# A change to a kernel

A Trainium2 kernel in raw Bass. Each change is traced through the code before it is run; then its result is given, and at the end why.

## The inputs

From the reference program:

~~~python
kernel_name = 'mk_gps_d1_gnn_r8_c4d255'
~~~

The reference program's inputs, by name, type and shape:

~~~text
x: float32 [6250, 256]
src: int32 [206250]
dst: int32 [206250]
edge_attr_16: float32 [206250, 16]
edge_attr_4: float32 [206250, 4]
L0_gnn_W_n: float32 [256, 256]
L0_gnn_attn_l: float32 [8, 32, 4]
L0_gnn_attn_r: float32 [8, 32, 4]
L0_gnn_attn_m: float32 [8, 16, 4]
L0_mix_Wqkv: float32 [256, 768]
L0_mix_Wout: float32 [256, 256]
L0_mix_gamma: float32 [256]
L0_ffn_Wr: float32 [256, 8]
L0_ffn_br: float32 [8]
L0_ffn_W1: float32 [8, 256, 256]
L0_ffn_b1: float32 [8, 256]
L0_ffn_g1: float32 [8, 256]
L0_ffn_be1: float32 [8, 256]
L0_ffn_m1: float32 [8, 256]
L0_ffn_v1: float32 [8, 256]
L0_ffn_W2: float32 [8, 256, 256]
L0_ffn_b2: float32 [8, 256]
L0_ffn_g2: float32 [8, 256]
L0_ffn_be2: float32 [8, 256]
L0_ffn_m2: float32 [8, 256]
L0_ffn_v2: float32 [8, 256]
L0_ffn_Wo: float32 [8, 256, 256]
L0_ffn_bo: float32 [8, 256]
~~~

## The kernel

This version passes the check below. Parts that the changes do not touch are left out, as marked.

~~~python
from contextlib import ExitStack
import concourse.bass as bass
from concourse import mybir
F32 = mybir.dt.float32
BF16 = mybir.dt.bfloat16
I32 = mybir.dt.int32
U16 = mybir.dt.uint16
F32R = mybir.dt.float32r
ALU = mybir.AluOpType
ACT = mybir.ActivationFunctionType
AX_X = mybir.AxisListType.X
RMAX = bass.bass_isa.ReduceOp.max
P = 128
N = 6250
NT = -(-N // P)
NP = NT * P
LAST = N - (NT - 1) * P
D = 256
KD = D // P
H = 8
DH = D // H
T = 4
HT = H * T
F = 16
E = 206250
C = 8
GE = C * P
G = -(-E // GE)
EP = G * GE
PAD_DST = 8191
V = G + NT - 1
VK = -(-V // P)
VP = VK * P
ROW = D + HT
HW = DH + 1
SUMS = H * HW + H
SLOTS = 4
EARLY = 6
NEG = -1.0e30
SLOPE = 0.2
THIRD = 1.0 / 3.0
FIRST = 6
LN_EPS = 1e-5
BN_EPS = 1e-3
SCALE = DH ** -0.5
X = 8
EL = EP // P
class Kit:
    def __init__(self, nc, ctx):
        self.nc, self.ctx = nc, ctx
    def sb(self, name, shape, dt=F32):
        return self.ctx.enter_context(self.nc.sbuf_tensor(name, shape, dt))
    def ps(self, name, shape, dt=F32):
        return self.ctx.enter_context(self.nc.psum_tensor(name, shape, dt))
    def sem(self, name):
        return self.ctx.enter_context(self.nc.semaphore(name))
def row_of(t, n=1):
    return bass.ds(t, n)
def settle(eng):
    eng.nop(nofuse=True)
def later(t):
    return not (isinstance(t, int) and t < 2)
def tiles(eng, *stages):
    def step(t, s):
        for body, lag in stages:
            if isinstance(t, int) and not 0 <= t - lag < NT:
                continue
            body(t - lag, (s + lag) % 2)
# ... lines 69 to 75 left out
def phase_nodes(nc, io, scr):
    with ExitStack() as ctx:
        kit = Kit(nc, ctx)
        sb, ps, sem = kit.sb, kit.ps, kit.sem
# ... lines 80 to 176 left out
        def _(sp):
            loads = [
# ... lines 179 to 181 left out
                (wout[:, :, :], io["Wout"].rearrange("(c p) n -> p c n", p=P)),
                (gamma[:, :], io["gamma"].rearrange("(a n) -> a n", a=1).broadcast_to([P, D])),
            ]
            for dst, src in loads:
                sp.dma_start(dst, src).then_inc(weights_in, 16)
            sp.wait_ge(zeroed, 1)
            for h in range(H):
                rows = slice(DH * (h % 4), DH * (h % 4) + DH)
                for side, name in enumerate(("attn_l", "attn_r")):
                    sp.dma_start(bd[rows, h // 4, HT * side + T * h:HT * side + T * h + T],
                                 io[name][h]).then_inc(blocks_in, 16)
            def load_x(t, s):
                if later(t):
                    sp.wait_ge(xn_ok, t - 1)
                sp.dma_start(xin[:, s, :], io["x"][row_of(t), :, :].rearrange("a p n -> (a p) n")) \
                    .then_inc(x_in[s], 16)
            tiles(sp, (load_x, 0))
            def reload(t, s):
                if later(t):
                    sp.wait_ge(mixf_ok, t - 1)
                sp.dma_start(xre[:, s, :], io["x"][row_of(t), :, :].rearrange("a p n -> (a p) n")) \
                    .then_inc(xre_in[s], 16)
# ... lines 204 to 216 left out
            def store_table(t, s):
                pool.wait_ge(trow_ok, t + 1)
                pool.wait_ge(er_ok, t + 1)
                pool.wait_ge(ident_ok, 2)
                pool.dma_start(scr["table"][row_of(t), :, :].rearrange("a p n -> (a p) n"),
                               trow[:, s, 0:ROW]).then_inc(table_out[s], 16)
                pool.dma_start(scr["er"][row_of(t), :, :].rearrange("a p n -> (a p) n"),
                               er3[:, s, :]).then_inc(table_out[s], 16)
# ... lines 225 to 227 left out
            def store_mix(t, s):
                pool.wait_ge(mixf_ok, t + 1)
                pool.wait_ge(ident_ok, 2)
                pool.dma_start(scr["xmix"][row_of(t), :, :].rearrange("a p n -> (a p) n"),
                               mixf[:, s, :]).then_inc(mix_out[s], 16)
# ... lines 233 to 238 left out
        def _(act):
# ... lines 240 to 243 left out
            def spread(t, s):
                act.wait_ge(var_ok, t + 1)
                act.activation(rstd[:, s, :], mv[:, s, 1:2], ACT.Sqrt, bias=eps[:, 0:1]).then_inc(std, 1)
            def turn(t, s):
                act.wait_ge(xnT_ps, t + 1)
                if later(t):
                    act.wait_ge(proj, t - 1)
                act.copy(xnT[:, s, :, :], ps_tr[s][:, :, :]).then_inc(xnT_ok, 1)
            def keep(t, s):
                act.wait_ge(proj, t + 1)
                if later(t):
                    act.wait_ge(er_ok, t - 1)
                    act.wait_ge(table_out[s], (t - s) * 16)
                act.copy(trow[:, s, :], ps_ft[s][:, 0:D + 2 * HT]).then_inc(trow_ok, 1)
                act.copy(qtile[:, row_of(t), :].rearrange("p a n -> p (a n)"),
                         ps_qk[s][:, 0:D]).then_inc(kept, 1)
                act.copy(ktile[:, row_of(t), :].rearrange("p a n -> p (a n)"),
                         ps_qk[s][:, D:2 * D]).then_inc(kept, 1)
                act.copy(vtile[:, row_of(t), :].rearrange("p a n -> p (a n)"),
                         ps_v[s][:, 0:D]).then_inc(kept, 1)
            tiles(act, (spread, 0), (turn, 1), (keep, 2))
            def exp_kq(t, s):
                act.wait_ge(ksub, t + 1)
                act.activation(kexp[:, s, :], kexp[:, s, :], ACT.Exp).then_inc(kexp_ok, 1)
                q = qtile[:, row_of(t), :].rearrange("p a n -> p (a n)")
                act.wait_ge(qsub, t + 1)
                act.activation(q, q, ACT.Exp).then_inc(qexp, 1)
            tiles(act, (exp_kq, 0))
            def turn_q(t, s):
                act.wait_ge(qT_ps, t + 1)
                if later(t):
                    act.wait_ge(out_mm, t - 1)
                act.copy(qT[:, s, :, :], ps_tr[s][:, :, :]).then_inc(qT_ok, 1)
            def deviate(t, s):
                act.wait_ge(ln_var, t + 1)
                act.activation(rstd[:, s, :], mv[:, s, 1:2], ACT.Sqrt, bias=eps[:, 0:1]).then_inc(ln_std, 1)
            tiles(act, (turn_q, 0), (deviate, 2))
        @block.vector
        def _(dve):
            def measure(t, s):
                dve.wait_ge(x_in[s], (t - s) * 8 + 16)
                dve.bn_stats(st[:, s, :], xin[:, s, :]).then_inc(stats, 1)
                dve.wait_ge(stats, t + 1)
                settle(dve)
                dve.bn_aggr(mv[:, s, :], st[:, s, :]).then_inc(var_ok, 1)
            def norm(t, s):
                dve.wait_ge(std, t + 1)
                dve.reciprocal(rstd[:, s, :], rstd[:, s, :]).then_inc(rstd_ok, 1)
                dve.wait_ge(rstd_ok, t + 1)
                if later(t):
                    dve.wait_ge(xnT_ps, t - 1)
                dve.tensor_scalar(xn[:, s, :], xin[:, s, :], mv[:, s, 0:1], rstd[:, s, 0:1],
                                  ALU.subtract, ALU.mult).then_inc(xn_ok, 1)
# ... lines 297 to 320 left out
            def shift(t, s):
                dve.wait_ge(kept, 3 * NT)
                if later(t):
                    dve.wait_ge(ctx_mm, t - 1)
                dve.tensor_tensor(kexp[:, s, :], ktile[:, row_of(t), :].rearrange("p a n -> p (a n)"),
                                  kmaxb[:, :], ALU.subtract).then_inc(ksub, 1)
                q = qtile[:, row_of(t), :].rearrange("p a (h d) -> p (a h) d", h=H)
                dve.tensor_reduce(qmax[:, s, :], q, AX_X, ALU.max).then_inc(qmax_ok, 1)
                dve.wait_ge(qmax_ok, t + 1)
                dve.tensor_tensor(q, q, qmax[:, s, :].unsqueeze(2).broadcast_to([P, H, DH]),
                                  ALU.subtract).then_inc(qsub, 1)
            def sum_q(t, s):
                dve.wait_ge(qexp, t + 1)
                settle(dve)
                dve.tensor_reduce(qsum[:, s, :], qtile[:, row_of(t), :].rearrange("p a (h d) -> p (a h) d", h=H),
                                  AX_X, ALU.add).then_inc(qsum_ok, 1)
                dve.wait_ge(qsum_ok, t + 1)
                dve.reciprocal(qrs[:, row_of(t), :].rearrange("p a h -> p (a h)"), qsum[:, s, :]).then_inc(qrec, 1)
# ... lines 339 to 342 left out
            for c in range(KD):
                for j in range(4):
                    r = slice(DH * j, DH * j + DH)
                    dve.tensor_copy(ctx_sb[r, c, DH * j:DH * j + DH],
                                    ps_ft[c][r, P * c + DH * j:P * c + DH * j + DH]).then_inc(ctx_c, 1)
                dve.reciprocal(rsum[:, c:c + 1], ps_ft[c][:, D:D + 1]).then_inc(rsum_ok, 1)
            dve.wait_ge(ctxT_ps, 1)
# ... lines 350 to 355 left out
            def soften(t, s):
                dve.wait_ge(qrec, NT)
                if later(t):
                    dve.wait_ge(qT_ps, t - 1)
                dve.tensor_tensor(qsm[:, s, :].rearrange("p (h d) -> p h d", h=H),
                                  qtile[:, row_of(t), :].rearrange("p a (h d) -> p (a h) d", h=H),
                                  qrs[:, row_of(t), :].rearrange("p a h -> p (a h)").unsqueeze(2)
                                  .broadcast_to([P, H, DH]), ALU.mult).then_inc(qsm_ok, 1)
            def measure_out(t, s):
                dve.wait_ge(out_mm, t + 1)
                dve.bn_stats(st[:, s, :], ps_v[s][:, 0:D]).then_inc(ln_st, 1)
                dve.wait_ge(ln_st, t + 1)
                settle(dve)
                dve.bn_aggr(mv[:, s, :], st[:, s, :]).then_inc(ln_var, 1)
# ... lines 370 to 394 left out
            def turn(t, s):
                pe.wait_ge(xn_ok, t + 1)
                if later(t):
                    pe.wait_ge(xnT_ok, t - 1)
                for k in range(KD):
                    last = pe.transpose(ps_tr[s][:, k, :], xn[:, s, k * P:k * P + P], ident[:, :])
                last.then_inc(xnT_ps, 1)
# ... lines 402 to 419 left out
            def context(t, s, start, stop):
                pe.wait_ge(kexp_ok, t + 1)
                for c in range(KD):
                    pe.matmul(ps_ft[c][:, 0:D], kexp[:, s, c * P:c * P + P],
                              vtile[:, row_of(t), :].rearrange("p a n -> p (a n)"),
                              start=start, stop=stop, skip_group_check=True)
                for c in range(KD):
                    last = pe.matmul(ps_ft[c][:, D:D + 1], kexp[:, s, c * P:c * P + P],
                                     real[:, row_of(t)], start=False, stop=stop, skip_group_check=True)
                last.then_inc(ctx_mm, 1)
# ... lines 430 to 444 left out
            def turn_q(t, s):
                pe.wait_ge(qsm_ok, t + 1)
                if later(t):
                    pe.wait_ge(qT_ok, t - 1)
                for k in range(KD):
                    last = pe.transpose(ps_tr[s][:, k, :], qsm[:, s, k * P:k * P + P], ident[:, :])
                last.then_inc(qT_ps, 1)
            def attend(t, s):
                pe.wait_ge(qT_ok, t + 1)
                if later(t):
                    pe.wait_ge(ln_n, t - 1)
                for k in range(KD):
                    last = pe.matmul(ps_v[s][:, 0:D], qT[:, s, k, :], mixw[:, k, :],
                                     start=(k == 0), stop=(k == KD - 1))
                last.then_inc(out_mm, 1)
            tiles(pe, (turn_q, 0), (attend, 1))
def phase_edge_tables(nc, io, scr):
    with ExitStack() as ctx:
        kit = Kit(nc, ctx)
        sb, sem = kit.sb, kit.sem
# ... lines 465 to 491 left out
        def _(sp):
            for dst, name in ((d_em, "dst_em"), (dn_em, "dst_next_em"), (d_lin, "dst_lin"), (dp_lin, "dst_prev_lin")):
                sp.dma_start(dst[:, :], io[name].rearrange("(p n) -> p n", p=P)).then_inc(loaded, 16)
            sp.dma_start(gf[:, :], io["group_first"].rearrange("(a n) -> a n", a=1).broadcast_to([P, G - 1])) \
                .then_inc(loaded, 16)
            sp.wait_ge(dm_ok, 1)
# ... lines 498 to 514 left out
        def _(pool):
            pool.iota(gidx[:, :], pattern=[[1, G - 1]], base=1, channel_multiplier=0).then_inc(iotas, 1)
            pool.iota(vcol[:, :], pattern=[[P, VK]], base=0, channel_multiplier=1).then_inc(iotas, 1)
        @block.vector
        def _(dve):
# ... lines 520 to 523 left out
            dve.wait_ge(step, 1)
            dve.tensor_scalar(pen[:, :], same[:, :], NEG, None, ALU.mult).then_inc(pen_ok, 1)
            dve.tensor_single_scalar(gt[:, :], gf[:, :], 7, ALU.arith_shift_right).then_inc(step, 1)
            dve.wait_ge(iotas, 2)
# ... lines 528 to 539 left out
def phase_edges(nc, io, scr):
    with ExitStack() as ctx:
        kit = Kit(nc, ctx)
        sb, ps, sem = kit.sb, kit.ps, kit.sem
# ... lines 544 to 549 left out
        pcol_i = sb("pcol_i", [P, 1], I32)
        pcol = sb("pcol", [P, 1])
        ident = sb("ident2", [P, P])
        bdm = sb("bdm", [C * F, C * HT])
        idx = sb("idx", [P, SLOTS, C], I32)
        a4 = sb("a4", [P, SLOTS, C * T])
        a16 = sb("a16", [C * F, SLOTS, P])
        dme = sb("dme", [P, SLOTS, C])
        d16r = sb("d16r", [P, SLOTS, GE], U16)
        penr = sb("penr", [H, SLOTS, GE + 1], BF16)
        er3 = sb("er3e", [P, SLOTS, 3 * HT], BF16)
        gat = sb("gat", [P, SLOTS, C, ROW])
        ohT = sb("ohT", [P, 2, GE], BF16)
        identb = sb("identb", [P, P], BF16)
        oh = sb("oh", [P, SLOTS, C, P])
        zm = sb("zm", [P, 2, C * HT])
        lg = sb("lg", [P, 2, C * H])
        e = sb("e", [P, 2, C * H])
        runf = sb("runf", [H, 2, GE])
        runm = sb("runm", [H, 2, GE])
        dlt = sb("dlt", [P, 2, C * H])
        msg = sb("msg", [P, 2, C, SUMS])
        acc = sb("acc", [P, 2, SUMS])
        absn = sb("absn", [P, 2, H])
        mm = sb("mm", [P, 2, 2, H])
        dd = sb("dd", [P, 2, 2, H])
        sc = sb("sc", [P, 2, 2, H])
        tmp = sb("tmp", [P, 2, H * HW])
        ps_z = [ps(f"ps_z{i}", [P, 512]) for i in range(2)]
        ps_e = ps("ps_e", [P, 1024])
        ps_m = ps("ps_m", [P, 512])
        ps_o = ps("ps_o", [P, C, P], BF16)
        ps_s = [ps(f"ps_s{i}", [P, 512]) for i in range(2)]
        tables_in = sem("g_tables_in")
        blocks_in = sem("g_blocks_in")
        pool_step = sem("g_pool_step")
        zeroed = sem("g_zeroed")
        pool_ok = sem("g_pool_ok")
        setup = sem("g_setup")
        setup_ok = sem("g_setup_ok")
        in_ = [sem(f"g_in{i}") for i in range(SLOTS)]
        gathered = [sem(f"g_gathered{i}") for i in range(SLOTS)]
        ohT_ok = sem("g_ohT_ok")
        oh_ps = sem("g_oh_ps")
        oh_ok = sem("g_oh_ok")
        z_mm = sem("g_z_mm")
        zm_ok = sem("g_zm_ok")
        lg_ok = sem("g_lg_ok")
        e_ok = sem("g_e_ok")
        eT_ps = sem("g_eT_ps")
        runf_ok = sem("g_runf_ok")
        runm_ok = sem("g_runm_ok")
        m_ps = sem("g_m_ps")
        dlt_ok = sem("g_dlt_ok")
        mend_ok = sem("g_mend_ok")
        p_ok = sem("g_p_ok")
        msg_ok = sem("g_msg_ok")
        sums = sem("g_sums")
        small = sem("g_small")
        dd_ok = sem("g_dd_ok")
        sc_ok = sem("g_sc_ok")
        max_ok = sem("g_max_ok")
        scaled = sem("g_scaled")
        acc_ok = sem("g_acc_ok")
        acc_out = [sem(f"g_acc_out{i}") for i in range(2)]
        LOADS = 7
        block = ctx.enter_context(nc.Block())
        def visits(eng, step):
            for v in range(FIRST):
                step(v, v % SLOTS)
            with eng.Fori(0, (V - FIRST) // SLOTS - 1) as k:
                for u in range(SLOTS):
                    step(k * SLOTS + (FIRST + u), (FIRST + u) % SLOTS)
            for v in range(V - SLOTS, V):
                step(v, v % SLOTS)
        @block.sync
        def _(sp):
            sp.dma_start(vg[:, :], scr["visit_group"].rearrange("(a n) -> a n", a=1)).then_inc(tables_in, 16)
            sp.dma_start(vt[:, :], scr["visit_tile"].rearrange("(a n) -> a n", a=1)).then_inc(tables_in, 16)
            sp.dma_start(tvb[:, 1:VP + 1], scr["visit_tile_f"].rearrange("(a n) -> a n", a=1)
                         .broadcast_to([P, VP])).then_inc(tables_in, 16)
            sp.wait_ge(zeroed, 1)
            for c in range(C):
# ... lines 633 to 635 left out
            def loads(g, t, s, before):
                before()
                sp.dma_start(idx[:, s, :], io["src"][row_of(g), :, :].rearrange("a p c -> (a p) c")).then_inc(in_[s], 16)
                sp.dma_start(a4[:, s, :], io["a4"][row_of(g), :, :].rearrange("a p c -> (a p) c")).then_inc(in_[s], 16)
                sp.dma_start(a16[:, s, :], io["a16"][row_of(g), :, :].rearrange("a p c -> (a p) c")).then_inc(in_[s], 16)
                sp.dma_start(dme[:, s, :], scr["dm"][row_of(g), :, :].rearrange("a p c -> (a p) c")).then_inc(in_[s], 16)
                sp.dma_start(d16r[:, s, :], scr["dst16"].rearrange("(g n) -> g n", n=GE)[row_of(g), :]
                             .broadcast_to([P, GE])).then_inc(in_[s], 16)
                sp.dma_start(penr[:, s, :], scr["pen"][row_of(g * GE, GE + 1)].rearrange("(a n) -> a n", a=1)
                             .broadcast_to([H, GE + 1])).then_inc(in_[s], 16)
                sp.dma_start(er3[:, s, :], scr["er"][row_of(t), :, :].rearrange("a p c -> (a p) c")).then_inc(in_[s], 16)
            def store(t, v, before):
                before()
                sp.dma_start(scr["acc"][row_of(t), :, :].rearrange("a p c -> (a p) c"),
                             acc[:, v, :]).then_inc(acc_out[v], 16)
            def of_visit(table, v, most):
                return sp.value_load(table[0:1, row_of(v)], min_val=0, max_val=most)
            for v in range(SLOTS):
                loads(of_visit(vg, v, G - 1), of_visit(vt, v, NT - 1), v, lambda: None)
            def step(v, s):
                g = of_visit(vg, v + SLOTS, G - 1)
                t = of_visit(vt, v + SLOTS, NT - 1)
                storing = not (isinstance(v, int) and v < 2)
                if storing:
                    t_before = of_visit(vt, v - 2, NT - 1)
                def slot_free():
                    sp.wait_ge(msg_ok, v + 1)
                    sp.wait_ge(z_mm, v + 1)
                    settle(sp)
                def summed():
                    sp.wait_ge(acc_ok, v - 1)
                    settle(sp)
                    if not (isinstance(v, int) and v == 2):
                        sp.wait_ge(acc_out[(s + 1) % 2], (v - 2 + (0 if s % 2 == 0 else 1)) * 8)
                    settle(sp)
                if storing:
                    store(t_before, s % 2, summed)
                loads(g, t, s, slot_free)
# ... lines 674 to 678 left out
            for v in range(V - SLOTS - 2, V):
                t_now = of_visit(vt, v, NT - 1)
                sp.wait_ge(acc_ok, v + 1)
                sp.wait_ge(acc_out[(v + 1) % 2], 16 * ((v + 1) // 2))
                sp.dma_start(scr["acc"][row_of(t_now), :, :].rearrange("a p c -> (a p) c"),
                             acc[:, v % 2, :]).then_inc(acc_out[v % 2], 16)
            sp.wait_ge(acc_out[0], 16 * (V // 2))
            sp.wait_ge(acc_out[1], 16 * (V // 2))
# ... lines 687 to 693 left out
                               base=0, pattern=[[-1, P]], channel_multiplier=1).then_inc(pool_ok, 1)
            pool.wait_ge(pool_ok, 2)
            pool.tensor_copy(identb[:, :], ident[:, :]).then_inc(pool_ok, 1)
            def gather(v, s):
                pool.wait_ge(in_[s], (v - s) * (4 * LOADS) + 16 * LOADS)
                pool.wait_ge(pool_ok, 3)
                settle(pool)
                for c in range(C):
                    pool.indirect_dma_start(
                        out=gat[:, s, c, :], out_offset=None, in_=scr["table_rows"],
                        in_offset=bass.IndirectOffsetOnAxis(ap=idx[:, s, c:c + 1], axis=0),
                    ).then_inc(gathered[s], 16)
            visits(pool, gather)
        @block.scalar
        def _(act):
            def weights(v, s):
                b = s % 2
                act.wait_ge(dlt_ok, v + 1)
                act.activation(msg[:, b, :, 0:H * HW].rearrange("p c (h w) -> p c h w", w=HW)[:, :, :, DH],
                               dlt[:, b, :].rearrange("p (c h) -> p c h", h=H), ACT.Exp,
                               scale=THIRD).then_inc(p_ok, 1)
            def one_hot(v, s):
                act.wait_ge(oh_ps, v + 1)
                if not (isinstance(v, int) and v < SLOTS):
                    act.wait_ge(sums, v - (SLOTS - 1))
                act.copy(oh[:, s, :, :], ps_o[:, 0:C, :]).then_inc(oh_ok, 1)
            def rescale(v, s):
                b, o = s % 2, (s + 1) % 2
                act.wait_ge(dd_ok, v + 1)
                act.activation(sc[:, b, :, :], dd[:, b, :, :], ACT.Exp, scale=THIRD).then_inc(sc_ok, 1)
                act.wait_ge(sc_ok, v + 1)
                for h in range(H):
                    cols = slice(h * HW, h * HW + HW)
                    act.mul(tmp[:, b, cols], ps_s[b][:, cols], sc[:, b, 1, h:h + 1]).then_inc(scaled, 1)
                    act.mul(acc[:, b, cols], acc[:, o, cols], sc[:, b, 0, h:h + 1]).then_inc(scaled, 1)
            one_hot(0, 0)
            def step(v, s):
                if not (isinstance(v, int) and v == V - 1):
                    one_hot(v + 1, (s + 1) % SLOTS)
                if not (isinstance(v, int) and v < 2):
                    rescale(v - 2, (s - 2) % SLOTS)
                weights(v, s)
            visits(act, step)
            rescale(V - 2, (V - 2) % SLOTS)
            rescale(V - 1, (V - 1) % SLOTS)
        @block.vector
        def _(dve):
            dve.memset(acc[:, :, :], 0.0).then_inc(setup, 1)
            dve.memset(tvb[:, 0:1], -1.0).then_inc(setup, 1)
            dve.wait_ge(pool_ok, 3)
            dve.wait_ge(tables_in, 48)
            dve.tensor_copy(pcol[:, :], pcol_i[:, :]).then_inc(setup, 1)
# ... lines 746 to 749 left out
            dve.wait_ge(setup, 6)
            dve.tensor_scalar(fresh[:, :], fresh[:, :], 2.0 * NEG, None, ALU.mult).then_inc(setup_ok, 1)
            dve.wait_ge(setup_ok, 1)
            def select(v, s):
                b = s % 2
                dve.wait_ge(in_[s], (v - s) * (4 * LOADS) + 16 * LOADS)
                if not (isinstance(v, int) and v < 2):
                    dve.wait_ge(oh_ps, v - 1)
                dve.tensor_scalar(ohT[:, b, :], d16r[:, s, :], nodeid[:, row_of(v)], None,
                                  ALU.is_equal).then_inc(ohT_ok, 1)
            select(0, 0)
            select(1, 1)
            def step(v, s):
                number = isinstance(v, int)
                b, o = s % 2, (s + 1) % 2
                merging = not (number and v < 2)
                w, ps_w = v - 2, (s - 2) % SLOTS % 2
                assert ps_w == b
                mrg = ps_s[b][:, 0:H * HW].rearrange("p (h w) -> p h w", w=HW)
                dve.wait_ge(z_mm, v + 1)
                dve.tensor_tensor(
                    zm[:, b, :].rearrange("p (c h t) -> p c h t", c=C, h=H),
                    ps_z[b][:, 0:C * HT].rearrange("p (c h t) -> p c h t", c=C, h=H),
                    a4[:, s, :].rearrange("p (c t) -> p c t", c=C).unsqueeze(2).broadcast_to([P, C, H, T]),
                    ALU.mult).then_inc(zm_ok, 1)
                if merging:
                    dve.wait_ge(sums, w + 1)
                    dve.tensor_scalar(absn[:, b, :], mrg[:, :, DH], 0.5, NEG, ALU.is_lt,
                                      ALU.mult).then_inc(small, 1)
                    dve.tensor_scalar(mm[:, b, 0, :], acc[:, o, H * HW:SUMS], fresh[:, row_of(w)], None,
                                      ALU.add).then_inc(small, 1)
                dve.wait_ge(zm_ok, v + 1)
                dve.tensor_reduce(lg[:, b, :], zm[:, b, :].rearrange("p (q t) -> p q t", t=T),
                                  AX_X, ALU.add).then_inc(lg_ok, 1)
                if merging:
                    dve.wait_ge(small, w * 3 + 2)
                    dve.tensor_tensor(mm[:, b, 1, :], ps_s[b][:, H * HW:SUMS], absn[:, b, :],
                                      ALU.add).then_inc(small, 1)
                dve.wait_ge(lg_ok, v + 1)
                dve.scalar_tensor_tensor(e[:, b, :], lg[:, b, :], SLOPE, lg[:, b, :], ALU.mult,
                                         ALU.max).then_inc(e_ok, 1)
                if merging:
                    dve.wait_ge(small, w * 3 + 3)
                    if not (number and v < 4):
                        dve.wait_ge(acc_out[b], (w - b) * 8)
                    dve.tensor_tensor(acc[:, b, H * HW:SUMS], mm[:, b, 0, :], mm[:, b, 1, :],
                                      ALU.max).then_inc(max_ok, 1)
                if not (number and v == 0):
                    messages(v - 1, (s - 1) % SLOTS)
                if merging:
                    dve.wait_ge(max_ok, w + 1)
                    below_new_maximum(b)
                dve.wait_ge(eT_ps, v + 1)
                if not (number and v < 2):
                    dve.wait_ge(m_ps, v - 1)
                dve.tensor_tensor_scan(runf[:, b, :], penr[:, s, 0:GE], ps_e[0:H, 0:GE], NEG,
                                       ALU.add, ALU.max).then_inc(runf_ok, 1)
                dve.wait_ge(runf_ok, v + 1)
                dve.tensor_tensor_scan(runm[:, b, ::-1], penr[:, s, GE:0:-1], runf[:, b, ::-1], NEG,
                                       ALU.add, ALU.max).then_inc(runm_ok, 1)
                if not (number and v >= V - 2):
                    select(v + 2, (s + 2) % SLOTS)
                dve.wait_ge(m_ps, v + 1)
                if merging:
                    dve.wait_ge(sums, v - 1)
                dve.tensor_tensor(dlt[:, b, :], e[:, b, :], ps_m[:, 0:C * H], ALU.subtract).then_inc(dlt_ok, 1)
                dve.tensor_tensor(msg[:, b, :, H * HW:SUMS],
                                  ps_m[:, 0:C * H].rearrange("p (c h) -> p c h", c=C),
                                  dme[:, s, :].unsqueeze(2).broadcast_to([P, C, H]),
                                  ALU.mult).then_inc(mend_ok, 1)
                if merging:
                    join(w, s)
            def messages(v, s):
                dve.wait_ge(p_ok, v + 1)
                dve.wait_ge(gathered[s], (v - s) * (4 * C) + 16 * C)
                m4 = msg[:, s % 2, :, 0:H * HW].rearrange("p c (h w) -> p c h w", w=HW)
                dve.tensor_tensor(m4[:, :, :, 0:DH],
                                  gat[:, s, :, 0:D].rearrange("p c (h d) -> p c h d", h=H),
                                  m4[:, :, :, DH:HW].broadcast_to([P, C, H, DH]),
                                  ALU.mult).then_inc(msg_ok, 1)
            def below_new_maximum(b):
                dve.tensor_tensor(dd[:, b, :, :], mm[:, b, :, :],
                                  acc[:, b, H * HW:SUMS].unsqueeze(1).broadcast_to([P, 2, H]),
                                  ALU.subtract).then_inc(dd_ok, 1)
            def join(v, s):
                b = s % 2
                dve.wait_ge(scaled, v * (2 * H) + 2 * H)
                dve.tensor_tensor(acc[:, b, 0:H * HW], acc[:, b, 0:H * HW], tmp[:, b, :],
                                  ALU.add).then_inc(acc_ok, 1)
            def merge_alone(v, s):
                b, o = s % 2, (s + 1) % 2
                dve.wait_ge(sums, v + 1)
                dve.tensor_scalar(absn[:, b, :], ps_s[b][:, 0:H * HW].rearrange("p (h w) -> p h w", w=HW)[:, :, DH],
                                  0.5, NEG, ALU.is_lt, ALU.mult).then_inc(small, 1)
                dve.tensor_scalar(mm[:, b, 0, :], acc[:, o, H * HW:SUMS], fresh[:, row_of(v)], None,
                                  ALU.add).then_inc(small, 1)
                dve.wait_ge(small, v * 3 + 2)
                dve.tensor_tensor(mm[:, b, 1, :], ps_s[b][:, H * HW:SUMS], absn[:, b, :],
                                  ALU.add).then_inc(small, 1)
                dve.wait_ge(small, v * 3 + 3)
                dve.wait_ge(acc_out[b], (v - b) * 8)
                dve.tensor_tensor(acc[:, b, H * HW:SUMS], mm[:, b, 0, :], mm[:, b, 1, :], ALU.max).then_inc(max_ok, 1)
                dve.wait_ge(max_ok, v + 1)
                below_new_maximum(b)
                join(v, s)
            visits(dve, step)
# ... lines 856 to 859 left out
        def _(pe):
# ... lines 861 to 871 left out
                    for part in range(3):
                        pe.matmul(ps_z[b][:, c * HT:(c + 1) * HT], ohT[:, b, c * P:(c + 1) * P],
                                  er3[:, s, part * HT:(part + 1) * HT], start=False,
                                  stop=False, skip_group_check=True)
                if not (isinstance(v, int) and v < 1):
                    pe.wait_ge(oh_ok, v)
                settle(pe)
                for c in range(C):
                    last = pe.transpose(ps_o[:, c, :], ohT[:, b, c * P:(c + 1) * P], identb[:, :])
                last.then_inc(oh_ps, 1)
            def source_terms(v, s):
                pe.wait_ge(gathered[s], (v - s) * (4 * C) + 16 * C)
                pe.matmul(ps_z[s % 2][:, 0:C * HT].rearrange("p (c n) -> p c n", c=C), ident[:, :],
                          gat[:, s, :, D:ROW], start=False, stop=True, skip_group_check=True).then_inc(z_mm, 1)
            def turn_logits(v, s):
                b = s % 2
                pe.wait_ge(e_ok, v + 1)
                if not (isinstance(v, int) and v < 1):
                    pe.wait_ge(runf_ok, v)
                for c in range(C):
                    last = pe.transpose(ps_e[0:H, c * P:(c + 1) * P], e[:, b, c * H:(c + 1) * H], ident[:, :])
                last.then_inc(eT_ps, 1)
            def turn_maxima(v, s):
                b = s % 2
                pe.wait_ge(runm_ok, v + 1)
                if not (isinstance(v, int) and v < 1):
                    pe.wait_ge(mend_ok, v)
                settle(pe)
                for c in range(C):
                    last = pe.transpose(ps_m[:, c * H:(c + 1) * H], runm[0:H, b, c * P:(c + 1) * P],
                                        ident[0:H, 0:H])
                last.then_inc(m_ps, 1)
            def segment_sums(v, s, chunks):
                b = s % 2
                if chunks[0] == 0:
                    pe.wait_ge(msg_ok, v + 1)
                    pe.wait_ge(mend_ok, v + 1)
                    pe.wait_ge(oh_ok, v + 1)
                    if not (isinstance(v, int) and v < 2):
                        pe.wait_ge(acc_ok, v - 1)
                for c in chunks:
                    last = pe.matmul(ps_s[b][:, 0:SUMS], oh[:, s, c, :], msg[:, b, c, :],
                                     start=(c == 0), stop=(c == C - 1), skip_group_check=True)
                if c == C - 1:
                    last.then_inc(sums, 1)
            edge_terms(0, 0)
            source_terms(0, 0)
            def step(v, s):
                more = not (isinstance(v, int) and v == V - 1)
                if more:
                    edge_terms(v + 1, (s + 1) % SLOTS)
                turn_logits(v, s)
                if not (isinstance(v, int) and v == 0):
                    segment_sums(v - 1, (s - 1) % SLOTS, range(0, EARLY))
                turn_maxima(v, s)
                if more:
                    source_terms(v + 1, (s + 1) % SLOTS)
                if not (isinstance(v, int) and v == 0):
                    segment_sums(v - 1, (s - 1) % SLOTS, range(EARLY, C))
            visits(pe, step)
            segment_sums(V - 1, (V - 1) % SLOTS, range(C))
def phase_ffn(nc, io, scr):
    B = 4
    NB = -(-NT // B)
    with ExitStack() as ctx:
        kit = Kit(nc, ctx)
        sb, ps, sem = kit.sb, kit.ps, kit.sem
# ... lines 939 to 944 left out
        bn = sb("bn", [P, 10, X * KD])
        sc = sb("fsc", [P, 2, X * KD])
        sh = sb("fsh", [P, 2, X * KD])
        ident = sb("ident3", [P, P])
# ... lines 949 to 1023 left out
        def halves(n):
            return -(-n // 2)
        FULL = NT // B
# ... lines 1027 to 1054 left out
        def _(sp):
            sp.dma_start(bn[:, :, :], io["bn"].rearrange("p (k n) -> p k n", k=10)).then_inc(bn_in, 16)
            sp.dma_start(wr[:, :, :], io["Wr"].rearrange("(c p) n -> p c n", p=P)).then_inc(weights_in, 16)
            sp.dma_start(brb[:, :], io["br"].rearrange("(a n) -> a n", a=1).broadcast_to([P, X])).then_inc(weights_in, 16)
            sp.dma_start(bo[:, :], io["bo"]).then_inc(weights_in, 16)
            def load(b, n):
                if not (isinstance(b, int) and b == 0):
                    sp.wait_ge(x2_ok, b)
                sp.dma_start(am[:, 0:n, :], scr["acc"][row_of(b * B, n), :, :].rearrange("a p c -> p a c")).then_inc(in_, 16)
                sp.dma_start(xm[:, 0:n, :], scr["xmix"][row_of(b * B, n), :, :].rearrange("a p c -> p a c")).then_inc(in_, 16)
            def load_weights(x):
                if x >= 2:
                    sp.wait_ge(w_parts, 3 * (x - 1))
                for i, name in enumerate(("W1", "W2", "Wo")):
                    sp.dma_start(w_raw[:, x % 2, i, :, :],
                                 io[name][x].rearrange("(c p) n -> p c n", p=P)).then_inc(w_in[x % 2], 16)
# ... lines 1071 to 1087 left out
            def store(b, s, n):
                pool.wait_ge(y_ok, b * (2 * X) + X * halves(n))
                pool.wait_ge(pool_ok, 3)
                if n == B:
                    pool.dma_start(io["out"][row_of(b * (B * P), B * P), :].rearrange("(a p) c -> p a c", p=P),
                                   y[:, s, :, :]).then_inc(y_out[s], 16)
                else:
                    pool.dma_start(io["out"][N - LAST:N, :], y[0:LAST, s, 0, :]).then_inc(y_out[s], 16)
# ... lines 1096 to 1104 left out
        def _(act):
            act.wait_ge(bn_in, 16)
            act.wait_ge(pool_ok, 3)
            for layer in range(2):
                act.activation(sc[:, layer, :], bn[:, 5 * layer + 4, :], ACT.Sqrt, bias=eps[:, 1:2]).then_inc(bn_sd, 1)
            act.wait_ge(bn_ok, 2)
            def prepare(b, s, n, x):
                if x == 1:
                    act.wait_ge(mv_ok, b + 1)
                    act.activation(sd[:, 0:n], mv[:, 0:n, 1], ACT.Sqrt, bias=eps[:, 0:1]).then_inc(sd_ok, 1)
                elif x == 2:
                    act.wait_ge(xnT_ps, b + 1)
                    act.copy(xnT[:, :, 0:n * P], ps_t[:, :, 0:n * P]).then_inc(xnT_ok, 1)
                elif x == 5:
                    act.wait_ge(ls_ok, b + 1)
                    act.activation(lo[:, 0:n, :], lo[:, 0:n, :], ACT.Exp).then_inc(le_ok, 1)
            def relu(b, n, x, layer, hid, raw):
                for m in range(KD):
                    act.activation(hid[:, m, 0:n * P], ps_h[2 * layer + m][:, 0:n * P], ACT.Relu,
                                   bias=sh[:, layer, x * KD + m:x * KD + m + 1],
                                   scale=sc[:, layer, x * KD + m:x * KD + m + 1]).then_inc(raw, 1)
            def up(b, s, n, x):
                act.wait_ge(h1_ps, b * X + (x + 1))
                if not (isinstance(b, int) and b == 0 and x == 0):
                    act.wait_ge(h1_ok, b * X + x)
                relu(b, n, x, 0, h1, h1_raw)
            def middle(b, s, n, x):
                act.wait_ge(h2_ps, b * X + (x + 1))
                if not (isinstance(b, int) and b == 0 and x == 0):
                    act.wait_ge(h2_ok, b * X + x)
                relu(b, n, x, 1, h2, h2_raw)
            blocks(act, prepare, up, middle, lambda b, s, n, x: None)
        @block.vector
        def _(dve):
            dve.wait_ge(bn_sd, 2)
            dve.reciprocal(sc[:, :, :], sc[:, :, :]).then_inc(bn_step, 1)
            for layer in range(2):
                dve.tensor_tensor(sh[:, layer, :], bn[:, 5 * layer, :], bn[:, 5 * layer + 3, :],
                                  ALU.subtract).then_inc(bn_step, 1)
            dve.wait_ge(bn_step, 3)
            for layer in range(2):
                dve.tensor_tensor(sc[:, layer, :], sc[:, layer, :], bn[:, 5 * layer + 1, :], ALU.mult).then_inc(bn_step, 1)
            dve.wait_ge(bn_step, 5)
            dve.tensor_tensor(sh[:, :, :], sh[:, :, :], sc[:, :, :], ALU.mult).then_inc(bn_step, 1)
            dve.wait_ge(bn_step, 6)
            for layer in range(2):
                dve.tensor_tensor(sh[:, layer, :], sh[:, layer, :], bn[:, 5 * layer + 2, :], ALU.add).then_inc(bn_ok, 1)
            dve.wait_ge(weights_in, 16 * 3)
            def split(hi, lo, whole, top, of, parts):
                dve.tensor_copy(hi, whole).then_inc(top, 1)
                dve.wait_ge(top, of)
                dve.tensor_tensor(lo, whole, hi.bitcast(F32), ALU.subtract).then_inc(parts, 1)
            def split_weights(x):
                dve.wait_ge(w_in[x % 2], 48 * (x // 2 + 1))
                for i in range(3):
                    split(w_hi[i][:, x, :, :], w_lo[i][:, x, :, :], w_raw[:, x % 2, i, :, :], w_top, 3 * x + i + 1, w_parts)
            def prepare(b, s, n, x):
                heads = am[:, 0:n, 0:H * HW].rearrange("p a (h w) -> p a h w", w=HW)
                if x == 0:
                    dve.wait_ge(in_, b * 32 + 32)
                    dve.tensor_scalar(rs[:, 0:n, :], heads[:, :, :, DH], 1e-30, None, ALU.max).then_inc(r0, 1)
                    dve.wait_ge(r0, b + 1)
                    dve.reciprocal(rs[:, 0:n, :], rs[:, 0:n, :]).then_inc(r1, 1)
                    dve.wait_ge(r1, b + 1)
                    for a in range(n):
                        dve.tensor_tensor(x2[:, s, a, :].rearrange("p (h d) -> p h d", h=H), heads[:, a, :, 0:DH],
                                          rs[:, a, :].unsqueeze(2).broadcast_to([P, H, DH]), ALU.mult).then_inc(v_ok, 1)
                    dve.wait_ge(v_ok, b * B + n)
                    dve.tensor_tensor(x2[:, s, 0:n, :], x2[:, s, 0:n, :], xm[:, 0:n, :], ALU.add).then_inc(x2_ok, 1)
# ... lines 1174 to 1191 left out
                elif x == 4:
                    dve.wait_ge(rt_ps, b + 1)
                    dve.tensor_tensor(lo[:, 0:n, :], ps_t[:, 0, 0:n * X].rearrange("p (a x) -> p a x", x=X),
                                      brb[:, :].unsqueeze(1).broadcast_to([P, n, X]), ALU.add).then_inc(lo_ok, 1)
                    dve.wait_ge(lo_ok, b + 1)
                    dve.tensor_reduce(lm[:, 0:n], lo[:, 0:n, :], AX_X, ALU.max).then_inc(lm_ok, 1)
                    dve.wait_ge(lm_ok, b + 1)
                    dve.tensor_tensor(lo[:, 0:n, :], lo[:, 0:n, :], lm[:, 0:n].unsqueeze(2).broadcast_to([P, n, X]),
                                      ALU.subtract).then_inc(ls_ok, 1)
                    split(xnT_hi[:, s, :, 0:n * P], xnT_lo[:, s, :, 0:n * P], xnT[:, :, 0:n * P], xnT_top, b + 1, xnT_parts)
                elif x == 5:
# ... lines 1203 to 1206 left out
                    dve.wait_ge(lrec_ok, b + 1)
                    dve.tensor_tensor(w[:, s, 0:n, :], lo[:, 0:n, :], lm[:, 0:n].unsqueeze(2).broadcast_to([P, n, X]),
                                      ALU.mult).then_inc(w_ok, 1)
                elif x == 6:
# ... lines 1211 to 1217 left out
            def up(b, s, n, x):
                dve.wait_ge(h1_raw, b * (2 * X) + (2 * x + 2))
                if not (isinstance(b, int) and b == 0 and x < 2):
                    dve.wait_ge(h2_ps, b * X + (x - 1))
                split(h1_hi[:, x % 2, :, 0:n * P], h1_lo[:, x % 2, :, 0:n * P], h1[:, :, 0:n * P],
                      h1_top, b * X + (x + 1), h1_ok)
            def middle(b, s, n, x):
                dve.wait_ge(h2_raw, b * (2 * X) + (2 * x + 2))
                if not (isinstance(b, int) and b == 0 and x < 2):
                    if x < 2:
                        dve.wait_ge(y_ps, b * (2 * X) + (2 * x - 2))
                    else:
                        dve.wait_ge(y_ps, b * (2 * X) + (x - 1) * halves(n))
                split(h2_hi[:, x % 2, :, 0:n * P], h2_lo[:, x % 2, :, 0:n * P], h2[:, :, 0:n * P],
                      h2_top, b * X + (x + 1), h2_ok)
                if isinstance(b, int) and b == 0 and x + 2 < X:
                    split_weights(x + 2)
            def down(b, s, n, x):
                for half in range(halves(n)):
                    dve.wait_ge(y_ps, b * (2 * X) + (x * halves(n) + half + 1))
                    if x == 0:
                        dve.wait_ge(y0_ok, b + 1)
                    else:
                        dve.wait_ge(y_ok, b * (2 * X) + ((x - 1) * halves(n) + half + 1))
                    for a in range(2 * half, min(2 * half + 2, n)):
                        ins = dve.scalar_tensor_tensor(y[:, s, a, :], ps_y[:, a, :], w[:, s, a, x:x + 1],
                                                       y[:, s, a, :], ALU.mult, ALU.add)
                    ins.then_inc(y_ok, 1)
            blocks(dve, prepare, up, middle, down)
        @block.tensor
        def _(pe):
# ... lines 1249 to 1277 left out
            def in_parts(out, a_hi, a_lo, b_hi, b_lo, start, stop):
                pe.matmul(out, a_hi, b_hi, start=start, stop=False)
                pe.matmul(out, a_hi, b_lo, start=False, stop=False)
                return pe.matmul(out, a_lo, b_hi, start=False, stop=stop)
            def layer(done, src_hi, src_lo, i, x, n):
                for m in range(KD):
                    for k in range(KD):
                        cols = slice(m * P, (m + 1) * P)
                        last = in_parts(ps_h[2 * i + m][:, 0:n * P], w_hi[i][:, x, k, cols], w_lo[i][:, x, k, cols],
                                        src_hi[:, k, 0:n * P], src_lo[:, k, 0:n * P], k == 0, k == KD - 1)
                last.then_inc(done, 1)
            def up(b, s, n, x):
                if isinstance(b, int) and b == 0:
                    pe.wait_ge(w_parts, 3 * x + 1)
                if not (isinstance(b, int) and b == 0 and x == 0):
                    pe.wait_ge(h1_raw, b * (2 * X) + 2 * x)
                pe.wait_ge(xnT_parts, b + 1)
                layer(h1_ps, xnT_hi[:, s, :, :], xnT_lo[:, s, :, :], 0, x, n)
            def middle(b, s, n, x):
                if isinstance(b, int) and b == 0:
                    pe.wait_ge(w_parts, 3 * x + 2)
                pe.wait_ge(h1_ok, b * X + (x + 1))
                if not (isinstance(b, int) and b == 0 and x == 0):
                    pe.wait_ge(h2_raw, b * (2 * X) + 2 * x)
                layer(h2_ps, h1_hi[:, x % 2, :, :], h1_lo[:, x % 2, :, :], 1, x, n)
# ... lines 1303 to 1318 left out
INPUTS = {
    "x": ((NT, P, D), F32), "W_n": ((D, D), F32), "W_nT": ((D, D), F32),
    "attn_l": ((H, DH, T), F32), "attn_r": ((H, DH, T), F32), "attn_m": ((H, F, T), F32),
    "Wqkv": ((D, 3 * D), F32), "Wout": ((D, D), F32), "gamma": ((D,), F32),
    "src": ((G, P, C), I32), "a4": ((G, P, C * T), F32), "a16": ((G, C * F, P), F32),
# ... lines 1324 to 1328 left out
SCRATCH = {
    "table": ((NT, P, ROW), F32), "er": ((NT, P, 3 * HT), BF16), "xmix": ((NT, P, D), F32),
    "dm": ((G, P, C), F32), "dst16": ((EP,), U16), "pen": ((EP + 1,), BF16),
    "visit_group": ((VP,), I32), "visit_tile": ((VP,), I32), "visit_tile_f": ((VP,), F32),
    "acc": ((NT, P, SUMS), F32),
}
def build(nc):
    io = {n: nc.dram_tensor(f"in_{n}", s, dt, kind="ExternalInput").ap() for n, (s, dt) in INPUTS.items()}
    io["out"] = nc.dram_tensor("out", (N, D), F32, kind="ExternalOutput").ap()
    scr = {n: nc.dram_tensor(f"scratch_{n}", s, dt).ap() for n, (s, dt) in SCRATCH.items()}
    scr["table_rows"] = scr["table"].rearrange("t p c -> (t p) c")
    phase_nodes(nc, io, scr)
    phase_edge_tables(nc, io, scr)
    phase_edges(nc, io, scr)
    phase_ffn(nc, io, scr)
def lay_out(i):
    import numpy as np
    def edges(a, fill=0):
        a = np.asarray(a)
        out = np.full((EP,) + a.shape[1:], fill, a.dtype)
        out[:E] = a
        return out
    def edge_major(a):
        return a.reshape(G, C, P).transpose(0, 2, 1)
    dst = edges(i["dst"], PAD_DST)
    following = np.full(EP, -1, dst.dtype)
    following[:-1] = dst[1:]
    following[GE - 1::GE] = -1
    before = np.full(EP, -1, dst.dtype)
    before[1:] = dst[:-1]
# ... lines 1359 to 1378 left out
def kernel(**inputs):
    import concourse.bacc as bacc
    from concourse.bass_utils import run_bass_kernel_spmd
    nc = bacc.Bacc("TRN2", target_bir_lowering=False, num_devices=1)
    build(nc)
    r = run_bass_kernel_spmd(nc, [lay_out(inputs)], core_ids=[0])
    return r.results[0]["out"]
~~~

## The check

Each version is built for the chip and then run in the instruction-level simulator with its race detector on. The run must end, and the outputs must be finite and agree with the reference within bounds. A version can fail by a data race, a semaphore race, a deadlock, NaN or inf, wrong values, a read of memory that it has not written, or a refusal by the build. The simulator fills memory that was never written with NaN and refuses most reads of bytes that still belong to an earlier tile. The race detector takes semaphore waits and drains, with what follows from them, as order. Queue order serves between TensorE's matmuls and transposes, except in the row-tile case below; on another engine it does not order a compute instruction's write after an earlier compute instruction's read, whatever the distance. It also counts as data races, when nothing orders them, two engines on one PSUM bank and 32-partition quadrant, reads included; two matmuls from different row tiles of one tiling mode into one bank and quadrant; and two Pool instructions in which different Q7 cores both read or both write the same 16 partitions, the cores being counted from each operand's start partition. A wait on an engine's compute instruction covers its earlier compute instructions. Most reads of SBUF or PSUM bytes last written under another tensor's name are refused, padding included.

## Change 1, to the kernel above

~~~diff
--- before.py
+++ after.py
@@ -565,7 +565,6 @@
         zm = sb("zm", [P, 2, C * HT])
         lg = sb("lg", [P, 2, C * H])
         e = sb("e", [P, 2, C * H])
-        runf = sb("runf", [H, 2, GE])
         runm = sb("runm", [H, 2, GE])
         dlt = sb("dlt", [P, 2, C * H])
         msg = sb("msg", [P, 2, C, SUMS])
@@ -574,10 +573,10 @@
         mm = sb("mm", [P, 2, 2, H])
         dd = sb("dd", [P, 2, 2, H])
         sc = sb("sc", [P, 2, 2, H])
-        tmp = sb("tmp", [P, 2, H * HW])
         ps_z = [ps(f"ps_z{i}", [P, 512]) for i in range(2)]
         ps_e = ps("ps_e", [P, 1024])
         ps_m = ps("ps_m", [P, 512])
+        ps_p = ps_m[:, 2 * C * H:3 * C * H].rearrange("p (c h) -> p c h", h=H)
         ps_o = ps("ps_o", [P, C, P], BF16)
         ps_s = [ps(f"ps_s{i}", [P, 512]) for i in range(2)]
         tables_in = sem("g_tables_in")
@@ -603,6 +602,7 @@
         dlt_ok = sem("g_dlt_ok")
         mend_ok = sem("g_mend_ok")
         p_ok = sem("g_p_ok")
+        pw_ok = sem("g_pw_ok")
         msg_ok = sem("g_msg_ok")
         sums = sem("g_sums")
         small = sem("g_small")
@@ -709,6 +709,10 @@
             def weights(v, s):
                 b = s % 2
                 act.wait_ge(dlt_ok, v + 1)
+                if not (isinstance(v, int) and v < 1):
+                    act.wait_ge(msg_ok, v)
+                act.activation(ps_p, dlt[:, b, :].rearrange("p (c h) -> p c h", h=H), ACT.Exp,
+                               scale=THIRD).then_inc(pw_ok, 1)
                 act.activation(msg[:, b, :, 0:H * HW].rearrange("p c (h w) -> p c h w", w=HW)[:, :, :, DH],
                                dlt[:, b, :].rearrange("p (c h) -> p c h", h=H), ACT.Exp,
                                scale=THIRD).then_inc(p_ok, 1)
@@ -724,7 +728,7 @@
                 act.wait_ge(sc_ok, v + 1)
                 for h in range(H):
                     cols = slice(h * HW, h * HW + HW)
-                    act.mul(tmp[:, b, cols], ps_s[b][:, cols], sc[:, b, 1, h:h + 1]).then_inc(scaled, 1)
+                    act.mul(ps_s[b][:, cols], ps_s[b][:, cols], sc[:, b, 1, h:h + 1]).then_inc(scaled, 1)
                     act.mul(acc[:, b, cols], acc[:, o, cols], sc[:, b, 0, h:h + 1]).then_inc(scaled, 1)
             one_hot(0, 0)
             def step(v, s):
@@ -802,10 +806,10 @@
                 dve.wait_ge(eT_ps, v + 1)
                 if not (number and v < 2):
                     dve.wait_ge(m_ps, v - 1)
-                dve.tensor_tensor_scan(runf[:, b, :], penr[:, s, 0:GE], ps_e[0:H, 0:GE], NEG,
+                dve.tensor_tensor_scan(ps_e[0:H, 0:GE], penr[:, s, 0:GE], ps_e[0:H, 0:GE], NEG,
                                        ALU.add, ALU.max).then_inc(runf_ok, 1)
                 dve.wait_ge(runf_ok, v + 1)
-                dve.tensor_tensor_scan(runm[:, b, ::-1], penr[:, s, GE:0:-1], runf[:, b, ::-1], NEG,
+                dve.tensor_tensor_scan(runm[:, b, ::-1], penr[:, s, GE:0:-1], ps_e[0:H, GE - 1::-1], NEG,
                                        ALU.add, ALU.max).then_inc(runm_ok, 1)
                 if not (number and v >= V - 2):
                     select(v + 2, (s + 2) % SLOTS)
@@ -820,12 +824,12 @@
                 if merging:
                     join(w, s)
             def messages(v, s):
-                dve.wait_ge(p_ok, v + 1)
+                dve.wait_ge(pw_ok, v + 1)
                 dve.wait_ge(gathered[s], (v - s) * (4 * C) + 16 * C)
                 m4 = msg[:, s % 2, :, 0:H * HW].rearrange("p c (h w) -> p c h w", w=HW)
                 dve.tensor_tensor(m4[:, :, :, 0:DH],
                                   gat[:, s, :, 0:D].rearrange("p c (h d) -> p c h d", h=H),
-                                  m4[:, :, :, DH:HW].broadcast_to([P, C, H, DH]),
+                                  ps_p.unsqueeze(3).broadcast_to([P, C, H, DH]),
                                   ALU.mult).then_inc(msg_ok, 1)
             def below_new_maximum(b):
                 dve.tensor_tensor(dd[:, b, :, :], mm[:, b, :, :],
@@ -834,7 +838,7 @@
             def join(v, s):
                 b = s % 2
                 dve.wait_ge(scaled, v * (2 * H) + 2 * H)
-                dve.tensor_tensor(acc[:, b, 0:H * HW], acc[:, b, 0:H * HW], tmp[:, b, :],
+                dve.tensor_tensor(acc[:, b, 0:H * HW], acc[:, b, 0:H * HW], ps_s[b][:, 0:H * HW],
                                   ALU.add).then_inc(acc_ok, 1)
             def merge_alone(v, s):
                 b, o = s % 2, (s + 1) % 2
@@ -887,7 +891,7 @@
                 b = s % 2
                 pe.wait_ge(e_ok, v + 1)
                 if not (isinstance(v, int) and v < 1):
-                    pe.wait_ge(runf_ok, v)
+                    pe.wait_ge(runm_ok, v)
                 for c in range(C):
                     last = pe.transpose(ps_e[0:H, c * P:(c + 1) * P], e[:, b, c * H:(c + 1) * H], ident[:, :])
                 last.then_inc(eT_ps, 1)
@@ -905,6 +909,7 @@
                 b = s % 2
                 if chunks[0] == 0:
                     pe.wait_ge(msg_ok, v + 1)
+                    pe.wait_ge(p_ok, v + 1)
                     pe.wait_ge(mend_ok, v + 1)
                     pe.wait_ge(oh_ok, v + 1)
                     if not (isinstance(v, int) and v < 2):
~~~

### Trace

1. The hunks, in order.
- `runf` (SBUF) is removed.
- `tmp` is removed; new view `ps_p` = `ps_m[:, 128:192]` as [128, 8, 8], since `C * H` = 64.
- New semaphore `pw_ok`.
- ACT `weights`: new wait `msg_ok >= v` for v ≥ 1; new Exp into `ps_p`, incrementing `pw_ok`, ahead of the Exp into `msg`.
- ACT `rescale`: `act.mul` scales `ps_s[b]` in place.
- DVE `step`: the forward scan writes `ps_e[0:H, 0:GE]` in place; the backward scan reads `ps_e` reversed.
- DVE `messages`: waits `pw_ok` instead of `p_ok`, reads `ps_p`.
- DVE `join`: reads `ps_s[b]` instead of `tmp`.
- PE `turn_logits`: waits `runm_ok >= v` instead of `runf_ok`.
- PE `segment_sums`: adds `p_ok >= v + 1`.

2. Banks and legality. `ps_m` is [128, 512] fp32, one 2 KiB bank. It now holds the maxima in columns 0:64 (PE writes, DVE reads) and `ps_p` in columns 128:192 (ACT writes, DVE reads), both on all 128 partitions. The Trainium skill, "PSUM — Partial Sum Buffer", states that two engines on one bank and quadrant collide even at disjoint columns, that PSUM writes by ACT or DVE need 4-byte dtypes, and that a DVE instruction takes at most one tensor input from PSUM. All new writes are fp32. Each scan has `penr` in SBUF and `ps_e` in PSUM; `messages` has `gat` and `ps_p`; `join` has `acc` and `ps_s[b]`. One PSUM input each, so the operands are legal. No PSUM tensor is added.

3. The new Exp and its DVE neighbour, visit 0. DVE issues in `step`:
`dve.tensor_tensor(dlt[:, b, :], e[:, b, :], ps_m[:, 0:C * H], ALU.subtract).then_inc(dlt_ok, 1)`
and directly after it
`dve.tensor_tensor(msg[:, b, :, H * HW:SUMS], ps_m[:, 0:C * H]..., dme..., ALU.mult).then_inc(mend_ok, 1)`.
ACT `step(0)` runs `one_hot(1, 1)`, skips `rescale`, then `weights(0, 0)`, whose only wait is `dlt_ok >= 1`; the `msg_ok` wait is skipped for v = 0. Is the write of `ps_p` ordered against the `mend_ok` read of the same bank? The wait on `dlt_ok` covers the `dlt` instruction and earlier DVE work, and the `mend_ok` instruction is later. Earlier ACT waits: `one_hot(1)` waits `oh_ps >= 2`, from `edge_terms(1)`, which PE issues before `turn_maxima(0)`, and the `mend_ok` instruction needs `m_ps >= 1`. So no earlier ACT wait can follow from it. In the other direction, DVE has no wait between the two lines, and its first wait on `pw_ok` is in `messages(0)` inside `step(1)`, after the read. ACT writing columns 128:192 and DVE reading columns 0:64 of the `ps_m` bank are unordered in all four quadrants. This is a bank conflict at visit 0.

4. The same pair on later visits. V = 202 + 49 − 1 = 250. At v = 1 the waits are `dlt_ok >= 2` and `msg_ok >= 1`; `messages(0)` is issued in DVE `step(1)` before the scans, hence before `dlt`. At v = 100, `msg_ok >= 100` is `messages(99)`, again earlier than `dlt` of visit 100; `rescale(98)` waits `dd_ok >= 99`, also earlier in that step. At v = 249 likewise. The new `msg_ok` wait only protects `ps_p` from being overwritten before `messages(v - 1)` reads it; it never reaches the `mend_ok` instruction of visit v. The conflict recurs on every visit.

5. PE against the `ps_m` bank. `turn_maxima(v)` waits `runm_ok >= v + 1`. For v = 1 that is the backward scan of `step(1)`, which follows `messages(0)`, which waited `pw_ok >= 1`. So the ACT write of `ps_p` for visit 0 and its DVE read precede the transposes of visit 1. ACT's next write, `weights(1)`, waits `dlt_ok >= 2`, which follows `m_ps >= 2`. The PE pairs are closed. `ps_p` is written by ACT as part of `ps_m` before the first read, through `pw_ok >= 1`, and the transposes write only columns 0:64, leaving its data alone.

6. `ps_e` in place. The forward scan of visit v waits `eT_ps >= v + 1`; the backward scan waits `runf_ok >= v + 1`. `turn_logits(v + 1)` overwrites `ps_e` after `runm_ok >= v + 1`, the last reader, and the transposes fill columns 0:1024 of partitions 0:8 anew. `ps_e[0:H, GE - 1::-1]` runs 1023 down to 0, the 1024 elements that `runf[:, b, ::-1]` gave. Is there a cycle? `runm_ok >= v` needs `eT_ps >= v`, issued in the previous PE step, so none. The Trainium skill does not say how an in-place scan behaves; input and output patterns are identical and ascending, and the forecast does not rest on it.

7. `ps_s[b]` in place. `rescale(w)` waits `dd_ok >= w + 1`, which follows `sums >= w + 1` and DVE's reads of `ps_s[b]` for `absn` and `mm[:, b, 1, :]`. `join(w)` waits `scaled >= 16w + 16`: 16 for w = 0, 4000 for w = 249, all sixteen `act.mul` of that visit. Between `dd_ok` and `join` DVE touches `ps_e`, `ps_m` and SBUF only. `segment_sums(w + 2)` waits `acc_ok >= w + 1` before rewriting the bank with `start=(c == 0)`, which overwrites the scaled values. This change is ordered throughout.

8. `msg` and the moved `p_ok` wait. `messages` no longer waits for the Exp that writes column `DH` of each head, and no longer reads it; it writes columns 0:32 of each 33, different elements. The reader of column `DH` is now the matmul alone, and `segment_sums(v)` waits `p_ok >= v + 1`. Overwrite of slot b: the Exp of visit v follows `dlt_ok >= v + 1`, behind `dve.wait_ge(sums, v - 1)`, so `segment_sums(v - 2)` has read it. The wait covers it.

9. Deadlock. `weights(v)` needs `msg_ok >= v`, which needs `pw_ok >= v` from `weights(v - 1)`, an earlier ACT instruction. `segment_sums(0)` in PE `step(1)` needs `p_ok >= 1`, which needs `dlt_ok >= 1` from DVE `step(0)`, behind `m_ps >= 1` from PE `step(0)`. Every wait points backwards. The DVE tail after `visits(dve, step)` and the head of `edge_terms` are left out and are not judged.

10. Weighing. Steps 5 to 9 close. Steps 3 and 4 leave one fault: the ACT write of `ps_p` and the DVE read of `ps_m[:, 0:C * H]` for `mend_ok` share a bank and quadrants with no wait between them, on every schedule, first at visit 0 of `phase_edges`. The check counts two engines on one bank and quadrant as a data race, so the forecast is a failure by PSUM bank conflict.

Verdict before the run: it fails with a data race (chance of passing: 5 in 100).

### Result

The version failed with a data race.

~~~text
PsumBankConflict: PSUM bank conflict (core 0): Activation WRITE(ps_m) and the earlier DVE READ(ps_m) both use PSUM bank 4, partitions 0-31, and nothing orders them: the earlier instruction is DVE instruction #1072 and engine Activation is only synchronized with DVE instructions through #1071.
Prior Instruction I-3155 : DVE TensorTensor out=[dt.float32@msg_set+264:[[4352, 128], [272, 8], [1, 8]]] in=[dt.float32@ps_m_set:[[512, 128], [1, 64]], dt.float32@dme_set:[[32, 128], [1, 8], [0, 8]]] op=AluOpType.mult  update:S[g_mend_ok]++1
Current Instruction I-2743 : ACT Activation wait:S[g_dlt_ok]>=1 out=[dt.float32@ps_m_set+128:[[512, 128], [1, 64]]] in=[dt.float32@dlt_set:[[128, 128], [1, 64]], 0, 0.3333333333333333, 0] func=ActivationFunctionType.Exp  update:S[g_pw_ok]++1
~~~

## Trying a fix

Step 3 found this: bank 4 is `ps_m`; DVE #1072 is the `mend_ok` multiply and #1071 the `dlt` subtract, all that `g_dlt_ok>=1` covers for the Exp into offset 128. `weights` has to wait for `mend_ok` as well.

~~~diff
--- before.py
+++ after.py
@@ -710,4 +710,5 @@
                 b = s % 2
                 act.wait_ge(dlt_ok, v + 1)
+                act.wait_ge(mend_ok, v + 1)
                 if not (isinstance(v, int) and v < 1):
                     act.wait_ge(msg_ok, v)
~~~

`mend_ok >= v + 1` puts both DVE reads of `ps_m` before the Exp, on every visit. No cycle arises: the multiply needs `m_ps >= v + 1` and older sums, nothing from `weights(v)`. The second Exp still reads `dlt` after `pw_ok`, but `sums`, behind `p_ok`, orders the slot's rewrite. What remains is the in-place forward scan, the interleaved writes of `msg` and the left-out DVE tail; a pass is likely. Chance of passing: 88 in 100.

The patched version passed the check.

The run confirms the added `mend_ok` wait in the simulator; the patched version was not run on a chip. The patch cures the fault and keeps all of the change. It gives up the overlap of the two Exps in `weights` with the `mend_ok` multiply. Issuing that multiply before the `dlt` subtract would let the `dlt_ok` wait cover both reads; no run tested this. The forecast set the left-out DVE tail aside as a risk.

## Why change 1 failed

The Trainium skill, "PSUM — Partial Sum Buffer", gives the rule: two engines must not use one bank and quadrant unordered, even at disjoint columns. In the original kernel ACT's Exp touched only SBUF (`dlt`, `msg`), so `dlt_ok` was enough.

A chip would meet this fault too when the two overlap (not run): that page reports status 1004 and mostly wrong data for colliding reads, while a write that collided only with a read, as here, landed intact.

The trace in hindsight. Step 3 decided it and holds; step 4's recurrence on later visits follows from the code but was not run. Recounted: G = 202, V = 250, `scaled` 16 and 4000, columns 128:192. The patched version differs only by one wait in `weights`, so its pass agrees with steps 5 to 9. For the simulator only, it also settles the in-place scan left open in step 6 and the left-out DVE tail and `edge_terms` head set aside in step 9.

To carry over. When a change puts a new view into spare columns of a PSUM tensor that another engine uses, list every access to that bank, reads included, and check that every two accesses by different engines that share a quadrant are ordered, in either direction. A wait on an instruction that comes before the other engine's access does not cover that access; a wait on that access or on a later compute instruction of its engine does.
